# A change to a kernel

A Trainium2 kernel in raw Bass. Each change is traced through the code before it is run; then its result is given, and at the end why.

## The inputs

From the reference program:

~~~python
kernel_name = 'mk_seq_postln_d1_jaxref_r8_b17c87'
_drawn_inputs = setup_inputs
def setup_inputs(seed: int=0):
    np.random.seed(seed)
    _w = jnp.asarray
    def _L0_attn_setup():
        import jax, jax.numpy as jnp
        import numpy as np
        B, N, D = (8, 128, 512)
        H = 8
        HEAD_DIM = D // H
        E = HEAD_DIM // H
        key = jax.random.key(seed)
        ks = jax.random.split(key, 7)
        s = 0.02
        return {'x': jax.random.normal(ks[0], (B, N, D), dtype=jnp.float32), 'Wqk_w': jax.random.normal(ks[1], (2 * HEAD_DIM, D), dtype=jnp.float32) * s, 'Wqk_b': jnp.zeros((2 * HEAD_DIM,), dtype=jnp.float32), 'Wv_w': jax.random.normal(ks[2], (HEAD_DIM, D), dtype=jnp.float32) * s, 'Wv_b': jnp.zeros((HEAD_DIM,), dtype=jnp.float32), 'Wo_w': jax.random.normal(ks[3], (D, HEAD_DIM), dtype=jnp.float32) * s, 'Wo_b': jnp.zeros((D,), dtype=jnp.float32)}
    _L0_attn_in = _L0_attn_setup()
    def _L0_ffn_setup():
        import jax, jax.numpy as jnp
        import numpy as np
        H = 512
        I = 1792
        G = 128
        def dequant(q, s, g=G):
            O, In = q.shape
            return (q.reshape(O, In // g, g).astype(s.dtype) * s[:, :, None]).reshape(O, In)
        key = jax.random.key(seed)
        ks = jax.random.split(key, 7)
        x = jax.random.normal(ks[0], (2, 256, H), dtype=jnp.float32)
        def mk_qlinear(kq, ksc, out_d, in_d):
            q = jax.random.randint(kq, (out_d, in_d), -8, 8, dtype=jnp.int32)
            s = jax.random.uniform(ksc, (out_d, in_d // G), dtype=jnp.float32, minval=0.005, maxval=0.02)
            return (q, s)
        gate_q, gate_s = mk_qlinear(ks[1], ks[2], I, H)
        up_q, up_s = mk_qlinear(ks[3], ks[4], I, H)
        down_q, down_s = mk_qlinear(ks[5], ks[6], H, I)
        return {'x': x, 'gate_q': gate_q, 'gate_s': gate_s, 'up_q': up_q, 'up_s': up_s, 'down_q': down_q, 'down_s': down_s}
    _L0_ffn_in = _L0_ffn_setup()
    _d = {'L0_attn_x': _L0_attn_in['x'], 'L0_attn_Wqk_w': _L0_attn_in['Wqk_w'], 'L0_attn_Wqk_b': _L0_attn_in['Wqk_b'], 'L0_attn_Wv_w': _L0_attn_in['Wv_w'], 'L0_attn_Wv_b': _L0_attn_in['Wv_b'], 'L0_attn_Wo_w': _L0_attn_in['Wo_w'], 'L0_attn_Wo_b': _L0_attn_in['Wo_b'], 'L0_ffn_gate_q': _L0_ffn_in['gate_q'], 'L0_ffn_gate_s': _L0_ffn_in['gate_s'], 'L0_ffn_up_q': _L0_ffn_in['up_q'], 'L0_ffn_up_s': _L0_ffn_in['up_s'], 'L0_ffn_down_q': _L0_ffn_in['down_q'], 'L0_ffn_down_s': _L0_ffn_in['down_s']}
    _x0 = _d['L0_attn_x']
    _d['L0_attn_x'] = jax.random.normal(jax.random.fold_in(jax.random.key(seed), 1), (2, 1024, 512), dtype=_x0.dtype)
    del _x0
    return _d
def setup_inputs(seed=0):
    import zlib
    import numpy as np
    out = dict(_drawn_inputs(seed))
    spreads = {'L0_attn_Wqk_b': (0.0, 0.8), 'L0_attn_Wv_b': (0.0, 0.8), 'L0_attn_Wo_b': (0.0, 0.1)}
    factors = {'L0_attn_Wqk_w': 8.0, 'L0_attn_Wv_w': 8.0, 'L0_attn_Wo_w': 8.0}
    for name, (base, spread) in spreads.items():
        noise = np.random.default_rng([zlib.crc32(name.encode()), seed]).standard_normal(out[name].shape)
        drawn = base * np.exp(spread * noise) if base else spread * noise
        out[name] = jnp.asarray(drawn.astype(out[name].dtype))
    for name, factor in factors.items():
        out[name] = (out[name] * factor).astype(out[name].dtype)
    return out
~~~

## The kernel

This version passes the check below. Parts that the changes do not touch are left out, as marked.

~~~python
from contextlib import ExitStack
import numpy as np
import concourse.bass as bass
from concourse import mybir
ALU = mybir.AluOpType
ACT = mybir.ActivationFunctionType
F32 = mybir.dt.float32
F16 = mybir.dt.float16
BF16 = mybir.dt.bfloat16
I32 = mybir.dt.int32
AX = mybir.AxisListType
P = 128
B, N, D = 2, 1024, 512
T = B * N
H, E = 8, 8
HD = H * E
I = 1792
C = D // P
G = I // P
TB = 512
NB = T // TB
BT = TB // P
KT = N // P
SLOTS = 12
KR = SLOTS * E
MROW = 9 * E
VC = 32
HG = 4
NG = H // HG
STEPS = NG * KT
ALL = NB * STEPS
FG = HG * BT * 2
FIRST = NB * NG * FG
AHEAD = FG + 14
TILES = NB * G
LAG = 6
NM = LAG + 2
EPS = 1e-5
WSCALE = 1024.0
MINUS_ONES = float(np.array([0xBF80BF80], np.uint32).view(np.float32)[0])
def build(nc, x, xT, wqkT, bqk, wvT, bv, woT, gq, gs, uq, us, dq, ds, out):
    ctx = ExitStack()
    with ctx:
        def sb(name, shape, dt):
            return ctx.enter_context(nc.sbuf_tensor(name, shape, dt))
        def sem(name):
            return ctx.enter_context(nc.semaphore(name))
        stack = [sb(f"stack{b}", [P, 2, H * N], BF16) for b in range(B)]
        ks = [stack[b][0:KR, 0, :].rearrange("p (h n) -> p h n", h=H) for b in range(B)]
        qs = [stack[b][0:KR, 1, :].rearrange("p (k h n) -> p k h n", k=N // TB, h=H) for b in range(B)]
        wd = stack[0][:, :, 0:G * D].bitcast(F16).rearrange("p s (g n) -> p s g n", g=G)
        mparts = stack[1][:, 0, 0:2 * NM * TB].bitcast(F16).rearrange("p (s k n) -> p s k n", s=2, k=NM)
        yt = stack[1][:, 1, 0:2 * BT * TB].bitcast(F32).rearrange("p (t n) -> p t n", t=BT)
        arena = sb("arena", [P, NB, C * TB], F32)
# ... lines 55 to 96 left out
        ps = ctx.enter_context(nc.psum_tensor("ps", [P, 8, TB], F32))
        bank = [ps[:, k, :] for k in range(8)]
        AVB, GUB = 6, 4
        RING, TAIL_RING = (4, 5, 7), (0, 1, 2)
        ds_scaled = nc.dram_tensor("ds_scaled", [G, D], F32, kind="Internal").ap()
# ... lines 102 to 110 left out
        s_sds = sem("down_scales_multiplied")
        s_sdd = sem("down_scales_stored")
        s_dq = [sem(f"down_q_loaded{k}") for k in range(2)]
        s_dsb = [sem(f"down_scales_spread{k}") for k in range(2)]
        s_id = sem("identity_ready")
        s_fill = sem("stack_rows_filled")
        s_zero = sem("v_zeroed")
        s_const = sem("constants_set")
        s_proj = sem("projection_full")
        s_projr = sem("projection_read")
        s_vt = sem("v_transposed")
        s_vc = sem("v_placed")
        s_split = sem("qk_residual_ready")
        s_parts = sem("qk_parts_ready")
        s_stk = [sem(f"k_and_q_block0_stacked{b}") for b in range(B)]
        s_stp = sem("rest_of_k_stacked0")
        s_stq = [sem(f"q_block1_stacked{b}") for b in range(B)]
        s_rf = sem("ring_full")
        s_rr = {"dve": sem("ring_read_by_dve"), "act": sem("ring_read_by_act")}
        s_mxc = sem("maxima_combined")
        s_msp = sem("maxima_split")
        s_mrow = sem("max_parts_ready")
        s_mld = [sem(f"max_rows_in_stack{g}") for g in range(NG)]
        s_scf = sem("scores_full")
        s_exp = sem("exp_done")
        s_av = sem("av_step_done")
        s_ave = sem("av_evacuated")
        s_rec = sem("denominators_inverted")
        s_bn = sem("ln_stats_of_tile")
        s_st = sem("ln_mean_variance_ready")
        s_ve = sem("ln_variance_plus_eps")
        s_rstd = sem("ln_inverse_ready")
        s_x1 = sem("x1_ready")
        s_hi = sem("x1t_high_ready")
        s_lo = sem("x1t_low_ready")
# ... lines 146 to 155 left out
        s_mh = sem("inner_high_ready")
        s_ml = sem("inner_low_ready")
        s_dn = sem("down_tile_done")
        s_dnl = sem("down_last_bank_done")
        s_ye = sem("down_evacuated")
        s_y = sem("down_added")
        s_res = sem("result_ready")
        s_out = sem("output_stored")
        block = ctx.enter_context(nc.Block())
        def ring_at(n):
            first = [("first", AHEAD + 4 * n + j, 0) for j in range(4) if AHEAD + 4 * n + j < FIRST]
            other = []
            f, r = divmod(n + 3, KT)
            if r == 0 and f < NB * NG:
                other.append(("M", f, 0))
            f, r = divmod(n - 9, KT)
            if r == 0 and 0 <= f:
                other.append(("avT", f, 0))
            u, r = divmod(n - STEPS, STEPS)
            if 0 <= u < NB - 1:
                if r == 2:
# ... lines 177 to 179 left out
                if r in X1T_AT:
                    other.append(("x1T", u, X1T_AT.index(r)))
            return first[0:2] + other + first[2:4]
        WO_AT, X1T_AT = (4, 6, 7, 8), (12, 13, 14, 15)
        before = [("first", n, 0) for n in range(AHEAD)]
        before.insert(FG + 5, ("M", 0, 0))
        tail = [("avT", NB * NG - 1, 0), ("attT", NB - 1, 0)] + [("wo", NB - 1, k) for k in range(BT)] \
            + [None, None, None] + [("x1T", NB - 1, c) for c in range(C)]
        def tail_at(t, half):
            i = 2 * t + half
            return [tail[i]] if i < len(tail) and tail[i] else []
        ring_order = before + [use for n in range(ALL) for use in ring_at(n)]
        BEFORE_TAIL = len(ring_order)
        ring_order = ring_order + [use for use in tail if use]
        ring_index = {use: i for i, use in enumerate(ring_order)}
        def ring_bank(*use):
            i = ring_index[use]
            return bank[RING[i % 3] if i < BEFORE_TAIL else TAIL_RING[i % 3]]
        def ring_count(*use):
            return ring_index[use] + 1
        def reader(use):
            return "act" if use[0] in ("attT", "x1T") else "dve"
        read_counts = []
        for i, use in enumerate(ring_order):
            read_counts.append(1 + sum(reader(other) == reader(use) for other in ring_order[:i]))
        def wait_read(engine, *use):
            engine.wait_ge(s_rr[reader(use)], read_counts[ring_index[use]])
        def wait_ring_read(engine, end):
            for name in ("dve", "act"):
                engine.wait_ge(s_rr[name], sum(reader(use) == name for use in ring_order[:end]))
        def k_slot(engine, b, i, j, done):
            r = (3 * i + j) * E
            engine.dma_start(ks[b][r:r + E, :, :], part[j][HD:2 * HD, :]).then_inc(done, 16)
        def q_slot(engine, b, i, j, block):
            r = (3 * i + j) * E
            engine.dma_start(qs[b][r:r + E, block, :, :], part[i][0:HD, block * TB:(block + 1) * TB])\
                  .then_inc((s_stk, s_stq)[block][b], 16)
        @block.sync
        def _(sp):
            def load_xt(b):
                for k in range(2):
                    if b == 0 and k == 0:
                        sp.dma_start(wqk_s[:], wqkT).then_inc(s_wqk, 16)
                    for c in range(C):
                        q0 = (2 * b + k) * TB
                        sp.dma_start(xt[k][:, c, :], xT[c, :, q0:q0 + TB]).then_inc(s_xt[k][c], 16)
                    if b == 0 and k == 0:
                        sp.dma_start(bqk_s[:], bqk).then_inc(s_bqk, 16)
            load_xt(0)
            sp.dma_start(wv_s[:], wvT).then_inc(s_wv, 16)
            sp.dma_start(bv_s[:], bv).then_inc(s_wv, 16)
            sp.wait_ge(s_fill, 2)
            for i in range(3):
                sp.wait_ge(s_parts, i + 1)
                for j in range(3):
                    q_slot(sp, 0, i, j, 0)
            for j in range(3):
                sp.wait_ge(s_parts, 3 + j + 1)
                k_slot(sp, 0, 0, j, s_stk[0])
            sp.wait_ge(s_proj, 3)
            load_xt(1)
            for i in range(3):
                for j in range(3):
                    q_slot(sp, 0, i, j, 1)
            sp.dma_start(wo_s[:], woT).then_inc(s_wo, 16)
            def max_rows(f):
                u, g = divmod(f, NG)
                sp.wait_ge(s_mrow, f + 1)
                sp.wait_ge(s_rf, ring_count("first", (f + 1) * FG - 1, 0))
                b, k = divmod(u, N // TB)
                for i in range(3):
                    dst = qs[b][MROW + i:MROW + i + 1, k, g * HG:(g + 1) * HG, :]
                    sp.dma_start(dst, mp[:, f % 2, i, :]).then_inc(s_mld[g], 16)
            max_rows(0)
            sp.dma_start(gs_s[:], gs).then_inc(s_sc, 16)
            sp.dma_start(us_s[:], us).then_inc(s_sc, 16)
            sp.dma_start(sdr[:], ds).then_inc(s_sdr, 16)
            max_rows(1)
            sp.dma_start(x1[:, 0:8, :], x[0:8].rearrange("t p n -> p t n")).then_inc(s_x[0], 16)
            max_rows(2)
            max_rows(3)
            sp.wait_ge(s_stk[1], 16 * 18)
            sp.wait_ge(s_stq[1], 16 * 9)
            sp.wait_ge(s_vt, B)
            sp.dma_start(x1[:, 8:16, :], x[8:16].rearrange("t p n -> p t n")).then_inc(s_x[1], 16)
            for f in range(4, NB * NG):
                max_rows(f)
            for blk in range(NB - 1):
                sp.wait_ge(s_res, BT * (blk + 1))
                sp.dma_start(out[blk * BT:(blk + 1) * BT].rearrange("t p n -> p t n"),
                             x1[:, blk * BT:(blk + 1) * BT, :]).then_inc(s_out, 16)
            for t in range(T // P - BT, T // P):
                sp.wait_ge(s_res, t + 1)
                sp.dma_start(out[t], x1[:, t, :]).then_inc(s_out, 16)
            sp.wait_ge(s_out, 16 * (NB - 1 + BT))
        @block.gpsimd
        def _(pool):
            nc.gpsimd.memset(ident[:], 0.0).then_inc(s_id, 1)
# ... lines 278 to 281 left out
            def fill(b):
                for k, value in enumerate((MINUS_ONES, 0.0)):
                    if 2 * b + k:
                        pool.wait_ge(s_fill, 2 * b + k)
                    nc.gpsimd.memset(stack[b][64:96, k, :].bitcast(F32), value).then_inc(s_fill, 1)
            fill(0)
            def inverse(n, tiles=slice(0, BT)):
                pool.wait_ge(s_st, n + 1)
                nc.gpsimd.tensor_scalar(veps[:, tiles], mv[:, tiles, 1], EPS, None, ALU.add).then_inc(s_ve, 1)
                pool.wait_ge(s_ve, n + 1)
                nc.gpsimd.tensor_tensor(rstd[:, tiles], veps[:, tiles], mhalf[:, tiles], ALU.pow).then_inc(s_rstd, 1)
            def load_down(g):
                if g >= 2:
                    pool.wait_ge(s_w32, g - 1)
                pool.dma_start(dqs[:, g % 2, :], dq[g]).then_inc(s_dq[g % 2], 16)
                pool.dma_start(dsb[:, g % 2, :], ds_scaled[g:g + 1, :].to_broadcast([P, D])).then_inc(s_dsb[g % 2], 16)
            def down_weights(g):
                if g + 1 < G:
                    load_down(g + 1)
                pool.wait_ge(s_dq[g % 2], 16 * (g // 2 + 1))
                pool.wait_ge(s_dsb[g % 2], 16 * (g // 2 + 1))
                if g:
                    pool.wait_ge(s_wl, g)
                else:
                    pool.wait_ge(s_fill, 4)
                nc.gpsimd.tensor_tensor(w32[:], dqs[:, g % 2, :], dsb[:, g % 2, :], ALU.mult).then_inc(s_w32, 1)
                if g == 0:
                    pool.wait_ge(s_scf, 2 * ALL // B)
                pool.wait_ge(s_w32, g + 1)
                nc.gpsimd.tensor_copy(wd[:, 0, g, :], w32[:]).then_inc(s_wh, 1)
                pool.wait_ge(s_wh, g + 1)
                nc.gpsimd.tensor_tensor(wd[:, 1, g, :], w32[:], wd[:, 0, g, :], ALU.subtract).then_inc(s_wl, 1)
                pool.wait_ge(s_wl, g + 1)
            for j in range(3):
                pool.wait_ge(s_parts, 3 + j + 1)
                for i in (1, 2):
                    k_slot(pool, 0, i, j, s_stp)
            pool.wait_ge(s_stk[0], 16 * 12)
            pool.wait_ge(s_stp, 16 * 6)
            for c in range(C):
                pool.dma_start(wg[:, c, :], gq[c]).then_inc(s_gu, 16)
                pool.dma_start(wu[:, c, :], uq[c]).then_inc(s_gu, 16)
            fill(1)
            pool.wait_ge(s_fill, 4)
            pool.wait_ge(s_projr, 5)
            pool.wait_ge(s_stq[0], 16 * 9)
            nc.gpsimd.tensor_copy(part[0], qkf).then_inc(s_parts, 1)
            pool.wait_ge(s_parts, 7)
            nc.gpsimd.tensor_tensor(res1, qkf, part[0], ALU.subtract).then_inc(s_split, 1)
            pool.wait_ge(s_split, 3)
            nc.gpsimd.tensor_copy(part[1], res1).then_inc(s_parts, 1)
            pool.wait_ge(s_parts, 8)
            nc.gpsimd.tensor_tensor(part[2], res1, part[1], ALU.subtract).then_inc(s_parts, 1)
            pool.wait_ge(s_parts, 9)
            for i in range(3):
                for j in range(3):
                    k_slot(pool, 1, i, j, s_stk[1])
                    q_slot(pool, 1, i, j, 0)
            for i in range(3):
                for j in range(3):
                    q_slot(pool, 1, i, j, 1)
            pool.wait_ge(s_sds, 1)
            pool.dma_start(ds_scaled, sdr[:]).then_inc(s_sdd, 16)
            pool.wait_ge(s_sdd, 16)
            def x1_low(u, c):
                pool.wait_ge(s_hi, u * C + c + 1)
                wait_read(pool, "x1T", u, c)
                nc.gpsimd.tensor_tensor(x1t[u][:, 1, c, :], x32[:, c, :], x1t[u][:, 0, c, :], ALU.subtract)\
                  .then_inc(s_lo, 1)
            inverse(0)
            load_down(0)
            for c in range(C):
                x1_low(0, c)
            for g in range(G):
                down_weights(g)
                if g == 3:
# ... lines 358 to 365 left out
            def inner_low(t):
                pool.wait_ge(s_mh, t + 1)
                if t:
                    pool.wait_ge(s_ml, t)
                if t >= NM:
                    pool.wait_ge(s_dn, t - NM + 1)
                nc.gpsimd.tensor_tensor(mparts[:, 1, t % NM, :], sg[t % 2], mparts[:, 0, t % NM, :],
                                        ALU.subtract).then_inc(s_ml, 1)
            def sums(t):
                for acc, half, summed, done in ((ag, bg, s_gsum, 3), (au, bu, s_usum, 4)):
                    pool.wait_ge(s_gud, 4 * t + done)
                    nc.gpsimd.tensor_tensor(acc[t % 2], acc[t % 2], half[t % 2], ALU.add).then_inc(summed, 1)
            for t in range(TILES + 1):
                blk, i = divmod(t, G)
                if t == 3:
                    inverse(NB - 1)
                if t:
                    inner_low(t - 1)
                if t < TILES:
                    sums(t)
                for half in range(2):
                    for use in tail_at(t, half):
                        if use[0] == "x1T":
                            x1_low(*use[1:])
                if t < TILES and blk and i == G - 1:
                    inverse(NB + blk - 1)
                if blk and t < TILES and LAG <= i < LAG + BT:
# ... lines 393 to 399 left out
        def _(act):
            def project(b):
                for k in range(2):
                    act.wait_ge(s_proj, 3 * b + k + 1)
                    if b and k == 0:
                        act.wait_ge(s_parts, 6)
                    nc.scalar.activation(qkf[:, k * TB:(k + 1) * TB], bank[k], ACT.Identity, bias=bqk_s[:])\
                      .then_inc(s_projr, 1)
# ... lines 408 to 410 left out
                else:
                    act.wait_ge(s_wv, 32)
                nc.scalar.activation(vtmp, bank[2], ACT.Identity, bias=bv_s[:]).then_inc(s_projr, 1)
            def exps(n):
                for pair in range(2):
                    pi = 2 * n + pair
                    act.wait_ge(s_scf, pi + 1)
                    if n >= 2:
                        act.wait_ge(s_av, n - 1)
                    nc.scalar.activation(pbuf[:, pi % 4, :].rearrange("p (a n) -> p a n", a=2),
                                         ps[:, 2 * (pi % 2):2 * (pi % 2) + 2, :], ACT.Exp).then_inc(s_exp, 1)
            def av_out(f):
                act.wait_ge(s_av, (f + 1) * KT)
                if f >= 2:
                    act.wait_ge(s_rf, ring_count("avT", f - 2, 0))
                nc.scalar.activation(avt[:, f % 2, :], bank[AVB], ACT.Copy).then_inc(s_ave, 1)
            def x1_high(u, c):
                act.wait_ge(s_rf, ring_count("x1T", u, c))
                if u == 2:
                    act.wait_ge(s_av, 2 * STEPS)
                nc.scalar.activation(x1t[u][:, 0, c, :], ring_bank("x1T", u, c), ACT.Copy).then_inc(s_hi, 1)
                if u:
                    act.wait_ge(s_lo, C * (u - 1) + c + 1)
                nc.scalar.activation(x32[:, c, :], ring_bank("x1T", u, c), ACT.Copy).then_inc(s_rr["act"], 1)
            def att_out(u):
                act.wait_ge(s_rf, ring_count("attT", u, 0))
                nc.scalar.activation(attT[:], ring_bank("attT", u, 0)[0:KR, :], ACT.Copy).then_inc(s_rr["act"], 1)
            def ring_use(kind, u, k):
                if kind == "x1T":
                    x1_high(u, k)
                if kind == "attT":
                    att_out(u)
# ... lines 443 to 447 left out
            for n in range(ALL):
                exps(n)
                if n and n % KT == 0:
                    av_out(n // KT - 1)
                for use in ring_at(n):
                    ring_use(*use)
            av_out(NB * NG - 1)
            def silu(t):
                act.wait_ge(s_gsum, t + 1)
                if t >= 2:
                    act.wait_ge(s_ml, t - 1)
                nc.scalar.activation(sg[t % 2], ag[t % 2], ACT.Silu).then_inc(s_silu, 1)
            def inner_high(t):
                act.wait_ge(s_mul, t + 1)
                if t >= NM:
                    act.wait_ge(s_dn, t - NM + 1)
                nc.scalar.activation(mparts[:, 0, t % NM, :], sg[t % 2], ACT.Copy).then_inc(s_mh, 1)
            def down_out(k, blk):
                act.wait_ge(s_dn, G * (blk + 1))
                if blk:
                    act.wait_ge(s_y, BT * (blk - 1) + k + 1)
                nc.scalar.activation(yt[:, k, :], bank[k], ACT.Copy, scale=1.0 / WSCALE).then_inc(s_ye, 1)
            act.wait_ge(s_sc, 32)
            act.wait_ge(s_av, ALL)
            def scale_group(t, c):
                i = t % G
                for n, (dst, scl) in enumerate((((ag, bg)[c // 2], gs_s), ((au, bu)[c // 2], us_s))):
                    act.wait_ge(s_guf, 8 * t + 2 * c + n + 1)
                    if t >= 2:
                        act.wait_ge(((s_silu, s_mul), (s_gsum, s_usum))[c // 2][n], t - 1)
                    elif t == 1 and c:
                        act.wait_ge(s_w32, G)
                    nc.scalar.activation(dst[t % 2], bank[GUB + n], ACT.Copy, scale=scl[:, i, c:c + 1])\
                      .then_inc(s_a0, 1)
            for t in range(TILES + 1):
                blk, i = divmod(t, G)
                if t < TILES:
                    scale_group(t, 0)
                for use in tail_at(t, 0):
                    ring_use(*use)
                if t:
                    silu(t - 1)
                if t < TILES:
                    scale_group(t, 2)
                if t:
                    inner_high(t - 1)
                for use in tail_at(t, 1):
                    ring_use(*use)
                if t < TILES and blk and i == LAG - 1:
                    for k in range(BT):
                        down_out(k, blk - 1)
        @block.tensor
        def _(pe):
            def projections(b):
                def qk(k, c):
                    pe.wait_ge(s_xt[k][c], 16 * (b + 1))
                    if b and c == 0:
                        pe.wait_ge(s_projr, 3 * b)
                    mm = nc.tensor.matmul(bank[k], wqk_s[:, c, :], xt[k][:, c, :], start=(c == 0), stop=(c == C - 1))
                    if c == C - 1:
                        mm.then_inc(s_proj, 1)
                def v(c):
                    for k in range(2):
                        mm = nc.tensor.matmul(bank[2][k * HD:(k + 1) * HD, :], wv_s[:, c, :], xt[k][:, c, :],
                                              start=(c == 0), stop=(c == C - 1))
                    if c == C - 1:
                        mm.then_inc(s_proj, 1)
                def vt():
                    pe.wait_ge(s_projr, 3 * (b + 1))
                    if b:
                        pe.wait_ge(s_vc, 2 * b)
                    else:
                        pe.wait_ge(s_id, 2)
                    for t in range(BT):
                        mm = nc.tensor.transpose(bank[3][:, t * P:(t + 1) * P], vtmp[:, t * P:(t + 1) * P], ident[:])
                    mm.then_inc(s_vt, 1)
                return [(qk, k, c) for k in range(2) for c in range(C)] + [(v, c) for c in range(C)] + [(vt,)]
            def first_pass(n):
                u, r = divmod(n, H * BT * 2)
                h, r = divmod(r, BT * 2)
                qt, half = divmod(r, 2)
                b, k = divmod(u, N // TB)
                if n == 0:
                    pe.wait_ge(s_stk[0], 16 * 12)
                    pe.wait_ge(s_stp, 16 * 6)
                elif n % (4 * FG) == 0:
                    pe.wait_ge(s_stk[b], 16 * 18)
                elif n % (2 * FG) == 0:
                    pe.wait_ge(s_stq[b], 16 * 9)
                nc.tensor.matmul(ring_bank("first", n, 0), qs[b][:, k, h, qt * P:(qt + 1) * P],
                                 ks[b][:, h, half * TB:(half + 1) * TB], start=True, stop=True).then_inc(s_rf, 1)
            def ring_use(kind, u, k):
                if ring_index[kind, u, k] >= 3:
                    wait_read(pe, *ring_order[ring_index[kind, u, k] - 3])
                if (kind, u, k) == tail[0]:
                    pe.wait_ge(s_exp, 2 * ALL)
                dst = ring_bank(kind, u, k)
                if kind == "first":
                    first_pass(u)
                    return
                if kind == "M":
                    pe.wait_ge(s_mxc, u + 1)
                    mm = nc.tensor.transpose(dst[0:HG * BT, 0:P], mx[:, u % 2, :], ident[:])
                elif kind == "avT":
                    pe.wait_ge(s_ave, u + 1)
                    for t in range(BT):
                        mm = nc.tensor.transpose(dst[:, t * P:(t + 1) * P], avt[:, u % 2, t * P:(t + 1) * P], ident[:])
                elif kind == "attT":
                    wait_read(pe, "avT", NG * u + 1, 0)
                    for t in range(BT):
                        mm = nc.tensor.transpose(dst[0:KR, t * P:(t + 1) * P], att[:, t, :], ident[:])
                elif kind == "wo":
                    if k == 0:
                        pe.wait_ge(s_wo, 16)
                        wait_read(pe, "attT", u, 0)
                    mm = nc.tensor.matmul(dst, attT[:, k * P:(k + 1) * P], wo_s[:], start=True, stop=True)
                else:
                    pe.wait_ge(s_x1, u + 1)
                    for t in range(BT):
                        mm = nc.tensor.transpose(dst[:, t * P:(t + 1) * P], x1[:, u * BT + t, k * P:(k + 1) * P],
                                                 ident[:])
                mm.then_inc(s_rf, 1)
            def scores(n, pair):
                u, s = divmod(n, STEPS)
# ... lines 572 to 580 left out
                for j in range(2):
                    h = g * HG + 2 * pair + j
                    mm = nc.tensor.matmul(bank[2 * (pi % 2) + j], ks[b][:, h, kt * P:(kt + 1) * P],
                                          qs[b][:, k, h, :], start=True, stop=True)
                mm.then_inc(s_scf, 1)
            def av(n):
                u, s = divmod(n, STEPS)
# ... lines 588 to 590 left out
                if n == 0:
                    pe.wait_ge(s_vc, 2 * B)
                if kt == 0 and n:
                    pe.wait_ge(s_ave, n // KT)
                for j in range(HG):
                    mm = nc.tensor.matmul(bank[AVB][j * VC:(j + 1) * VC, :], vst[b][:, kt, g * HG + j, :],
                                          pbuf[:, (2 * n + j // 2) % 4, (j % 2) * TB:(j % 2 + 1) * TB],
                                          start=(kt == 0), stop=(kt == KT - 1))
                mm.then_inc(s_av, 1)
            def piece(p):
                p[0](*p[1:])
            pe.wait_ge(s_wqk, 16)
            for n, p in enumerate(projections(0)):
                if n == 2 * C:
                    pe.wait_ge(s_wv, 32)
                piece(p)
            later = projections(1)
            for n, use in enumerate(before):
                ring_use(*use)
                if n >= 8 and n % 2 and later:
                    piece(later.pop(0))
            for n in range(ALL):
# ... lines 613 to 619 left out
                    ring_use(*use)
                if n:
                    av(n - 1)
                for use in uses[max(1, len(uses) - late):]:
                    ring_use(*use)
            av(ALL - 1)
            def down(t):
                blk, i = divmod(t, G)
                pe.wait_ge(s_ml, t + 1)
                if t == 0:
                    pe.wait_ge(s_wl, G)
                    wait_ring_read(pe, len(ring_order))
                if i == 0 and blk:
                    pe.wait_ge(s_ye, BT * blk)
                for k in range(BT):
                    for n, (a, w) in enumerate(((0, 0), (0, 1), (1, 0))):
                        mm = nc.tensor.matmul(bank[k], mparts[:, a, t % NM, k * P:(k + 1) * P], wd[:, w, i, :],
                                              start=(i == 0 and n == 0), stop=(i == G - 1 and n == 2))
                    if t == TILES - 1:
                        mm.then_inc(s_dnl, 1)
                if t < TILES - 1:
                    mm.then_inc(s_dn, 1)
            pe.wait_ge(s_gu, 16 * 2 * C)
            wait_ring_read(pe, BEFORE_TAIL)
            for t in range(TILES + LAG):
                blk, i = divmod(t, G)
                if t < TILES and i == 0:
                    pe.wait_ge(s_hi, C * (blk + 1))
                    pe.wait_ge(s_lo, C * (blk + 1))
                if t < TILES:
                    for j in range(8):
                        c, n = divmod(j, 2)
                        w = (wg, wu)[n]
                        if j >= 4 or t:
                            pe.wait_ge((s_a0, s_gud)[c % 2], 4 * t + 2 * (c // 2) + n - 1)
                        elif j == AVB - GUB:
                            pe.wait_ge(s_ave, NB * NG)
                        for a in range(2):
                            mm = nc.tensor.matmul(bank[GUB + j % 4], w[:, c, i * P:(i + 1) * P], x1t[blk][:, a, c, :],
                                                  start=(a == 0), stop=(a == 1))
                        mm.then_inc(s_guf, 1)
                        if j in (2, 6):
                            for use in tail_at(t, j // 4):
                                ring_use(*use)
                if t >= LAG:
                    down(t - LAG)
        @block.vector
        def _(dve):
            nc.vector.memset(mhalf[:], -0.5).then_inc(s_const, 1)
            nc.vector.memset(att[:], 0.0).then_inc(s_zero, 1)
            nc.vector.memset(arena[:, 2:4, :], 0.0).then_inc(s_zero, 1)
            dve.wait_ge(s_zero, 2)
            nc.vector.memset(att[:, :, HD:HD + 1], 1.0)
            for b in range(B):
                nc.vector.memset(vst[b][:, :, :, E:E + 1], float(HD) ** 0.5)
            def split(k):
                cols = slice(k * TB, (k + 1) * TB)
                dve.wait_ge(s_projr, k + 1)
                nc.vector.tensor_copy(part[0][:, cols], qkf[:, cols]).then_inc(s_parts, 1)
                dve.wait_ge(s_parts, 3 * k + 1)
                nc.vector.tensor_tensor(res1[:, cols], qkf[:, cols], part[0][:, cols], ALU.subtract)\
                  .then_inc(s_split, 1)
                dve.wait_ge(s_split, k + 1)
                nc.vector.tensor_copy(part[1][:, cols], res1[:, cols]).then_inc(s_parts, 1)
                dve.wait_ge(s_parts, 3 * k + 2)
                nc.vector.tensor_tensor(part[2][:, cols], res1[:, cols], part[1][:, cols], ALU.subtract)\
                  .then_inc(s_parts, 1)
            def place_v(b):
                dve.wait_ge(s_vt, b + 1)
                for k in range(2):
                    src = bank[3].rearrange("p (t k h e) -> p t k h e", t=BT, k=2, h=H)[:, :, k, :, :]
                    nc.vector.tensor_copy(vst[b][:, k * BT:(k + 1) * BT, :, 0:E], src).then_inc(s_vc, 1)
            def reduce(n):
                f, r = divmod(n, HG * BT * 2)
                qh, half = divmod(r, 2)
                dve.wait_ge(s_rf, ring_count("first", n, 0))
                nc.vector.tensor_reduce(mxh[:, f % 2, qh, half:half + 1], ring_bank("first", n, 0), AX.X, ALU.max)\
                  .then_inc(s_rr["dve"], 1)
            def combine(f):
                wait_read(dve, "first", (f + 1) * FG - 1, 0)
                if f >= 2:
                    dve.wait_ge(s_rf, ring_count("M", f - 2, 0))
                nc.vector.tensor_tensor(mx[:, f % 2, :], mxh[:, f % 2, :, 0], mxh[:, f % 2, :, 1], ALU.max)\
                  .then_inc(s_mxc, 1)
# ... lines 704 to 718 left out
            def normalise(f):
                dve.wait_ge(s_rf, ring_count("avT", f, 0))
                g = f % NG
                src = ring_bank("avT", f, 0).rearrange("p (t h v) -> p t h v", t=BT, h=HG)
                nc.vector.reciprocal(rec[:], src[:, :, :, E]).then_inc(s_rec, 1)
                dve.wait_ge(s_rec, f + 1)
                dst = att[:, :, g * HG * E:(g + 1) * HG * E].rearrange("p t (h e) -> p t h e", h=HG)
                nc.vector.tensor_tensor(dst, src[:, :, :, 0:E], rec[:].unsqueeze(3).to_broadcast([P, BT, HG, E]),
                                        ALU.mult).then_inc(s_rr["dve"], 1)
            def add_attention(u, t):
                dve.wait_ge(s_rf, ring_count("wo", u, t))
                if t == 0:
                    dve.wait_ge(s_x[u * TB // N], 16)
                x1_t = x1[:, u * BT + t, :]
                nc.vector.tensor_tensor(x1_t, ring_bank("wo", u, t), x1_t, ALU.add).then_inc(s_rr["dve"], 1)
                wait_read(dve, "wo", u, t)
                nc.vector.bn_stats(st[:, t, :], x1_t).then_inc(s_bn, 1)
            def mean_variance(n):
                dve.wait_ge(s_bn, BT * (n + 1))
                for t in range(BT):
                    op = nc.vector.bn_aggr(mv[:, t, :], st[:, t, :])
                op.then_inc(s_st, 1)
            def apply(n, done):
                blk = n % NB
                dve.wait_ge(s_rstd, n + 1)
                for t in range(BT):
                    x1_t = x1[:, blk * BT + t, :]
                    op = nc.vector.tensor_scalar(x1_t, x1_t, mv[:, t, 0:1], rstd[:, t:t + 1], ALU.subtract, ALU.mult)
                    if done is s_res:
                        op.then_inc(s_res, 1)
                if done is not s_res:
                    op.then_inc(done, 1)
            split(0)
            split(1)
            place_v(0)
            def ring_use(kind, u, k):
                if kind == "first":
                    reduce(u)
                    if (u + 1) % FG == 0:
                        combine(u // FG)
                elif kind == "M":
                    split_max(u)
                elif kind == "avT":
                    normalise(u)
                elif kind == "wo":
                    add_attention(u, k)
            for n, use in enumerate(before):
                ring_use(*use)
                if n == AHEAD - 2:
                    place_v(1)
            for n in range(ALL):
                for use in ring_at(n):
                    ring_use(*use)
                if n == 12:
                    dve.wait_ge(s_sdr, 16)
                    nc.vector.tensor_scalar(sdr[:], sdr[:], WSCALE, None, ALU.mult).then_inc(s_sds, 1)
                if n > STEPS and n % STEPS == 8:
                    mean_variance(n // STEPS - 1)
                if n > STEPS and n % STEPS == 10:
                    apply(n // STEPS - 1, s_x1)
            def product(t):
                dve.wait_ge(s_silu, t + 1)
                dve.wait_ge(s_usum, t + 1)
                nc.vector.tensor_tensor(sg[t % 2], sg[t % 2], au[t % 2], ALU.mult).then_inc(s_mul, 1)
            def stats(blk, t):
                dve.wait_ge(s_y, BT * blk + t + 1)
                nc.vector.bn_stats(st[:, t, :], x1[:, blk * BT + t, :]).then_inc(s_bn, 1)
            for t in range(TILES + 1):
                blk, i = divmod(t, G)
                for c in (1, 3):
                    for n, (acc, scl) in enumerate((((ag, bg)[c // 2], gs_s), ((au, bu)[c // 2], us_s))):
                        if t < TILES:
                            dve.wait_ge(s_guf, 8 * t + 2 * c + n + 1)
                            dve.wait_ge(s_a0, 4 * t + c + n)
                            nc.vector.scalar_tensor_tensor(out=acc[t % 2], in0=bank[GUB + 2 + n],
                                                           scalar=scl[:, i, c:c + 1], in1=acc[t % 2],
                                                           op0=ALU.mult, op1=ALU.add).then_inc(s_gud, 1)
                    for use in tail_at(t, c // 2):
                        ring_use(*use)
                    if c == 1 and t:
                        product(t - 1)
                if t == 2:
                    mean_variance(NB - 1)
                if t == 3:
                    apply(NB - 1, s_x1)
                if t < TILES and blk and LAG + 3 <= i < LAG + 3 + BT:
                    stats(blk - 1, i - LAG - 3)
                if t < TILES and blk and i == LAG + 2 + BT:
                    mean_variance(NB + blk - 1)
                if blk >= 2 and i == 0:
                    apply(NB + blk - 2, s_res)
            for k in range(BT):
                n = (NB - 1) * BT + k
                dve.wait_ge(s_dnl, k + 1)
                nc.vector.scalar_tensor_tensor(out=x1[:, n, :], in0=bank[k], scalar=1.0 / WSCALE, in1=x1[:, n, :],
                                               op0=ALU.mult, op1=ALU.add).then_inc(s_y, 1)
                stats(NB - 1, k)
                dve.wait_ge(s_bn, BT * (2 * NB - 1) + k + 1)
                nc.vector.bn_aggr(mv[:, k, :], st[:, k, :]).then_inc(s_st, 1)
            for k in range(BT):
                x1_t = x1[:, (NB - 1) * BT + k, :]
                dve.wait_ge(s_rstd, 2 * NB + k)
                nc.vector.tensor_scalar(x1_t, x1_t, mv[:, k, 0:1], rstd[:, k:k + 1], ALU.subtract, ALU.mult)\
                  .then_inc(s_res, 1)
def kernel(L0_attn_x, L0_attn_Wqk_w, L0_attn_Wqk_b, L0_attn_Wv_w, L0_attn_Wv_b, L0_attn_Wo_w, L0_attn_Wo_b,
           L0_ffn_gate_q, L0_ffn_gate_s, L0_ffn_up_q, L0_ffn_up_s, L0_ffn_down_q, L0_ffn_down_s):
# ... lines 825 to 851 left out
    args = [nc.dram_tensor(name, a.shape, mybir.dt.from_np(a.dtype), kind="ExternalInput").ap()
            for name, a in arrays.items()]
    out = nc.dram_tensor("out", (T // P, P, D), F32, kind="ExternalOutput").ap()
# ... lines 855 to 858 left out
~~~

## The check

Each version is built for the chip and then run in the instruction-level simulator with its race detector on. The run must end, and the outputs must be finite and agree with the reference within bounds. A version can fail by a data race, a semaphore race, a deadlock, NaN or inf, wrong values, a read of memory that it has not written, or a refusal by the build. The simulator fills memory that was never written with NaN and refuses most reads of bytes that still belong to an earlier tile.

## Change 1, to the kernel above

~~~diff
--- before.py
+++ after.py
@@ -34,6 +34,7 @@
 AHEAD = FG + 14
 TILES = NB * G
 LAG = 6
+LAST = 3
 NM = LAG + 2
 EPS = 1e-5
 WSCALE = 1024.0
@@ -123,7 +124,7 @@
         s_split = sem("qk_residual_ready")
         s_parts = sem("qk_parts_ready")
         s_stk = [sem(f"k_and_q_block0_stacked{b}") for b in range(B)]
-        s_stp = sem("rest_of_k_stacked0")
+        s_stp = sem("rest_stacked0")
         s_stq = [sem(f"q_block1_stacked{b}") for b in range(B)]
         s_rf = sem("ring_full")
         s_rr = {"dve": sem("ring_read_by_dve"), "act": sem("ring_read_by_act")}
@@ -210,10 +211,10 @@
         def k_slot(engine, b, i, j, done):
             r = (3 * i + j) * E
             engine.dma_start(ks[b][r:r + E, :, :], part[j][HD:2 * HD, :]).then_inc(done, 16)
-        def q_slot(engine, b, i, j, block):
+        def q_slot(engine, b, i, j, block, done):
             r = (3 * i + j) * E
             engine.dma_start(qs[b][r:r + E, block, :, :], part[i][0:HD, block * TB:(block + 1) * TB])\
-                  .then_inc((s_stk, s_stq)[block][b], 16)
+                  .then_inc(done, 16)
         @block.sync
         def _(sp):
             def load_xt(b):
@@ -231,16 +232,17 @@
             sp.wait_ge(s_fill, 2)
             for i in range(3):
                 sp.wait_ge(s_parts, i + 1)
-                for j in range(3):
-                    q_slot(sp, 0, i, j, 0)
+                for j in range(2):
+                    q_slot(sp, 0, i, j, 0, s_stk[0])
             for j in range(3):
                 sp.wait_ge(s_parts, 3 + j + 1)
-                k_slot(sp, 0, 0, j, s_stk[0])
+                for i in range(2):
+                    k_slot(sp, 0, i, j, s_stk[0])
             sp.wait_ge(s_proj, 3)
             load_xt(1)
             for i in range(3):
                 for j in range(3):
-                    q_slot(sp, 0, i, j, 1)
+                    q_slot(sp, 0, i, j, 1, s_stq[0])
             sp.dma_start(wo_s[:], woT).then_inc(s_wo, 16)
             def max_rows(f):
                 u, g = divmod(f, NG)
@@ -312,10 +314,13 @@
                 pool.wait_ge(s_wh, g + 1)
                 nc.gpsimd.tensor_tensor(wd[:, 1, g, :], w32[:], wd[:, 0, g, :], ALU.subtract).then_inc(s_wl, 1)
                 pool.wait_ge(s_wl, g + 1)
+            pool.wait_ge(s_fill, 2)
+            for i in range(3):
+                pool.wait_ge(s_parts, i + 1)
+                q_slot(pool, 0, i, 2, 0, s_stp)
             for j in range(3):
                 pool.wait_ge(s_parts, 3 + j + 1)
-                for i in (1, 2):
-                    k_slot(pool, 0, i, j, s_stp)
+                k_slot(pool, 0, 2, j, s_stp)
             pool.wait_ge(s_stk[0], 16 * 12)
             pool.wait_ge(s_stp, 16 * 6)
             for c in range(C):
@@ -336,10 +341,10 @@
             for i in range(3):
                 for j in range(3):
                     k_slot(pool, 1, i, j, s_stk[1])
-                    q_slot(pool, 1, i, j, 0)
+                    q_slot(pool, 1, i, j, 0, s_stk[1])
             for i in range(3):
                 for j in range(3):
-                    q_slot(pool, 1, i, j, 1)
+                    q_slot(pool, 1, i, j, 1, s_stq[1])
             pool.wait_ge(s_sds, 1)
             pool.dma_start(ds_scaled, sdr[:]).then_inc(s_sdd, 16)
             pool.wait_ge(s_sdd, 16)
@@ -483,6 +488,9 @@
                 blk, i = divmod(t, G)
                 if t < TILES:
                     scale_group(t, 0)
+                if t < TILES and blk and i == LAG:
+                    down_out(2, blk - 1)
+                    down_out(3, blk - 1)
                 for use in tail_at(t, 0):
                     ring_use(*use)
                 if t:
@@ -494,8 +502,8 @@
                 for use in tail_at(t, 1):
                     ring_use(*use)
                 if t < TILES and blk and i == LAG - 1:
-                    for k in range(BT):
-                        down_out(k, blk - 1)
+                    down_out(0, blk - 1)
+                    down_out(1, blk - 1)
         @block.tensor
         def _(pe):
             def projections(b):
@@ -632,13 +640,14 @@
                 if i == 0 and blk:
                     pe.wait_ge(s_ye, BT * blk)
                 for k in range(BT):
-                    for n, (a, w) in enumerate(((0, 0), (0, 1), (1, 0))):
-                        mm = nc.tensor.matmul(bank[k], mparts[:, a, t % NM, k * P:(k + 1) * P], wd[:, w, i, :],
-                                              start=(i == 0 and n == 0), stop=(i == G - 1 and n == 2))
-                    if t == TILES - 1:
-                        mm.then_inc(s_dnl, 1)
-                if t < TILES - 1:
-                    mm.then_inc(s_dn, 1)
+                    mm = down_bank(t, k)
+                mm.then_inc(s_dn, 1)
+            def down_bank(t, k):
+                i = t % G
+                for n, (a, w) in enumerate(((0, 0), (0, 1), (1, 0))):
+                    mm = nc.tensor.matmul(bank[k], mparts[:, a, t % NM, k * P:(k + 1) * P], wd[:, w, i, :],
+                                          start=(i == 0 and n == 0), stop=(i == G - 1 and n == 2))
+                return mm
             pe.wait_ge(s_gu, 16 * 2 * C)
             wait_ring_read(pe, BEFORE_TAIL)
             for t in range(TILES + LAG):
@@ -661,8 +670,13 @@
                         if j in (2, 6):
                             for use in tail_at(t, j // 4):
                                 ring_use(*use)
-                if t >= LAG:
+                if LAG <= t < TILES + LAG - LAST:
                     down(t - LAG)
+            pe.wait_ge(s_ml, TILES)
+            for k in range(BT):
+                for t in range(TILES - LAST, TILES):
+                    mm = down_bank(t, k)
+                mm.then_inc(s_dnl, 1)
         @block.vector
         def _(dve):
             nc.vector.memset(mhalf[:], -0.5).then_inc(s_const, 1)
@@ -738,15 +752,15 @@
                 for t in range(BT):
                     op = nc.vector.bn_aggr(mv[:, t, :], st[:, t, :])
                 op.then_inc(s_st, 1)
-            def apply(n, done):
+            def apply(n, done, tiles=range(BT)):
                 blk = n % NB
                 dve.wait_ge(s_rstd, n + 1)
-                for t in range(BT):
+                for t in tiles:
                     x1_t = x1[:, blk * BT + t, :]
                     op = nc.vector.tensor_scalar(x1_t, x1_t, mv[:, t, 0:1], rstd[:, t:t + 1], ALU.subtract, ALU.mult)
                     if done is s_res:
                         op.then_inc(s_res, 1)
-                if done is not s_res:
+                if done is not s_res and t == BT - 1:
                     op.then_inc(done, 1)
             split(0)
             split(1)
@@ -774,8 +788,9 @@
                     nc.vector.tensor_scalar(sdr[:], sdr[:], WSCALE, None, ALU.mult).then_inc(s_sds, 1)
                 if n > STEPS and n % STEPS == 8:
                     mean_variance(n // STEPS - 1)
-                if n > STEPS and n % STEPS == 10:
-                    apply(n // STEPS - 1, s_x1)
+                if n > STEPS and n % STEPS in (10, 11):
+                    half = n % STEPS - 10
+                    apply(n // STEPS - 1, s_x1, range(2 * half, 2 * half + 2))
             def product(t):
                 dve.wait_ge(s_silu, t + 1)
                 dve.wait_ge(s_usum, t + 1)
~~~

### Trace

1. The hunks, in order.
   - `LAST = 3` is new; `s_stp` only changes its name string.
   - `q_slot` takes its semaphore as an argument.
   - SP now copies q slots j=0,1 and k slots i=0,1 of batch 0. Pool copies q slots j=2 and k slots i=2, counted on `s_stp`, after a new `s_fill` wait.
   - Batch 1 and block 1 calls name `s_stk[1]`, `s_stq[0]` and `s_stq[1]`.
   - ACT splits the four `down_out` calls: 0,1 at `i == LAG - 1`, and 2,3 in the next trip (banks 0-3, `yt`, `s_ye`).
   - PE moves three matmuls into `down_bank`. The last three tiles run bank by bank after the loop (`s_dn`, `s_dnl`, `mparts`).
   - DVE `apply` runs in two halves at remainders 10 and 11 (`x1`, `s_x1`).

2. Stack counts. SP puts 3·2 q and 3·2 k increments on `s_stk[0]`: 12, or 192. Pool puts 3 q and 3 k on `s_stp`: 6, or 96. The waits are `16 * 12` and `16 * 6` in both `first_pass` and Pool. Each equals its full total, so no partial DMA count can meet it early. The Trainium skill's page "DMA: Bandwidth & Descriptors" says only the full count means the data landed, and the full count is what is asked.

3. Coverage. The q pairs (i,j) are j=0,1 from SP and j=2 from Pool: nine. The k pairs are i=0,1 from SP and i=2 from Pool: nine. Rows are `(3*i+j)*E`, so 0 to 71 are each written once per half. Batch 1 still has 9+9 on `s_stk[1]`, matching `16 * 18`, and 9 on `s_stq[1]`.

4. Could a Pool copy land before a fill? Slot i=2, j=2 starts at row 64, inside the filled 64:96. Pool now has `pool.wait_ge(s_fill, 2)` ahead of both its q and k copies, and `fill(0)` gives both increments. SP's block 0 q slots and its k slots go no further than row 63, and it holds the same wait.

5. Are the parts ready? Pool q slot i waits `s_parts` i+1. DVE's `split(0)` raises 1,2,3 after parts 0,1,2 in columns 0:512. The k slots wait 3+j+1, after `split(1)` finished part j, so both halves of the 1024 columns exist. SP's order (q, then k) uses the same counts.

6. Does anything overwrite `part` under the moved reads? Pool writes batch 1's `part[0]` after `s_stk[0]` 192, `s_stp` 96 and `s_stq[0]` 144. All batch 0 copies are inside these totals. Pool's earlier stop at `s_parts` 1 needs ACT `project` and DVE `split`, and before them PE's projections and SP's loads. `fill(0)` and the visible identity memset stand ahead of it, so no printed wait closes a cycle. Lines 278-281, before these copies, are left out and are unchanged.

7. ACT `down_out`, first trip blk=1. At t=19 (i=5), calls 0 and 1 wait `s_dn` 14. PE's `down(13)` runs at its t=19 and gives it. At t=20 ACT runs `scale_group(20, 0)`, then calls 2 and 3 with the same count. PE at t=20 first issues gate/up, then `down(14)` waits `s_ye` 4.
   Does PE block ACT before ACT reaches calls 2 and 3? ACT needs `s_guf` 161 and 162, from j=0,1 of t=20. PE's j=0 waits `s_a0` 79 = 4·20-1, and j=1 waits 80; both come from ACT's t=19. They precede `down(14)`, so there is no cycle.
   PE j=4,5 wait `s_a0` 81 and 82, raised by `scale_group(20, 0)` before the moved calls.

8. Are banks 2 and 3 protected while their reads are later? `down(14)` with start flags waits for `s_ye` 4, all four ACT reads, before touching any of banks 0-3. Gate/up uses banks 4-7. The PSUM page forbids two engines in one bank and quadrant at once; this wait and the `s_dn` wait keep PE and ACT apart.

9. `yt` reuse, middle trip blk=2: `down_out(k, 1)` waits `s_y` k+1, at most 4. Pool adds those four at i=6..9 of blk 1, long earlier. The Pool add itself (lines 393-399) is left out. Whether it waits for one or all four of `s_ye`, ACT's calls 2 and 3 need only `s_dn` and older `s_y`, so neither form closes a loop. ACT's `inner_high(19)` still follows these calls, and nothing they await needs it: `down(13)` asks for `s_ml` 14 only. At blk=3, t=47/48, the count is `s_dn` 42, supplied by `down(41)` at PE's t=47.

10. PE's tail. The guard is 6 <= t < 59, so `down` covers tiles 0 to 52, raising `s_dn` to 53. Does any reader now starve? `inner_high(55)` and `inner_low(55)` ask 55-8+1 = 48. The largest `down_out` wait is 42. Both are below 53.
    Tiles 53, 54, 55 follow for each bank.

11. Operands of the tail: `pe.wait_ge(s_ml, TILES)` asks 56, and `inner_low` runs for 0..55. `s_ml` follows `s_mh` for the high half too. Slots are 53%8=5, 6 and 7, and no tile above 55 reuses them.
    Start is true only for i=0. Here i=11, 12, 13, so accumulation continues in bank k with no clearing, and stop falls at i=13, n=2. Each bank carries one group, so interleaving by bank leaves its `has_written` bits alone.

12. Name and increments: `down_bank` is defined before the loop that calls `down`. It returns the last matmul, so `mm` is bound. `s_dnl` goes up after tile 55 of bank k, four times. DVE waits k+1 and reads bank k while PE writes k+1 or later: distinct banks. The TensorE page says matmuls complete in program order, so the increment covers tiles 53 and 54 too. DVE's own count `s_y` reaches 12 earlier, through `stats(2, 3)`, before its final increments.

13. `apply` halves. STEPS=16. At n=26, half 0 handles tiles 0,1 and raises nothing, since t ends at 1. At n=27, half 1 handles 2,3 and raises `s_x1` to 1. Remainders 10 and 11 of n=42,43 give u=1, and 58,59 give u=2. n=10,11 are excluded by `n > STEPS`. `apply(NB - 1, s_x1)` keeps all four tiles, and the `s_res` form still increments per tile.

14. Can PE need `s_x1` before DVE can reach it? `x1T` begins at remainder 12, n=28. DVE must first serve `ring_at(27)`, whose uses precede `x1T` in `ring_order`, so PE has issued them before it stops. `split_max` and part of `ring_at` are left out, but neither changed.

15. Values between the halves: `mv` is next written by `mean_variance` at n=40. `rstd` is rewritten only after that raises `s_st` to 2, behind both halves on DVE's strict FIFO queue. The uses at remainder 11 are `first` reductions, which write only `mxh`. Tiles 0,1 finish ahead of the op for tile 3, whose increment PE awaits.

16. Weighing. All semaphore totals match their waits. The riskiest new access is the late ACT read of banks 2 and 3, next to PE's restart of those banks; `pe.wait_ge(s_ye, BT * blk)` closes it. The tail reads of `mparts` are closed by `pe.wait_ge(s_ml, TILES)`. The remaining doubt lies in the left-out Pool lines. The forecast is a pass.

Verdict before the run: it passes the check (chance of passing: 93 in 100).

### Result

The version passed the check.

## Why change 1 passed

A near version failed with a data race:

~~~text
RaceCondition: Single-core race (core 0)
WRITE(stack0) without proper synchronization with prior op WRITE(stack0) which is Pool instruction #9, but this WRITE is only synchronized with Pool instructions through #8. The current op is SDMA packets on SWDGE queue 0 (qPoolDynamic) engines 0,1,2,3,4,5,6,7 (#2 on engine 0).
Prior Instruction I-175 :  PL Memset wait:S[stack_rows_filled]>=1 out=[dt.float32@stack0_set+528384:[[8192, 32], [1, 4096]]] mode=Const constant=0  update:S[stack_rows_filled]++1
[cut]
~~~

From that version to this one:

~~~diff
--- before.py
+++ after.py
@@ -315,4 +315,5 @@
                 nc.gpsimd.tensor_tensor(wd[:, 1, g, :], w32[:], wd[:, 0, g, :], ALU.subtract).then_inc(s_wl, 1)
                 pool.wait_ge(s_wl, g + 1)
+            pool.wait_ge(s_fill, 2)
             for i in range(3):
                 pool.wait_ge(s_parts, i + 1)
@@ -752,13 +753,13 @@
                     op = nc.vector.bn_aggr(mv[:, t, :], st[:, t, :])
                 op.then_inc(s_st, 1)
-            def apply(n, done):
+            def apply(n, done, tiles=range(BT)):
                 blk = n % NB
                 dve.wait_ge(s_rstd, n + 1)
-                for t in range(BT):
+                for t in tiles:
                     x1_t = x1[:, blk * BT + t, :]
                     op = nc.vector.tensor_scalar(x1_t, x1_t, mv[:, t, 0:1], rstd[:, t:t + 1], ALU.subtract, ALU.mult)
                     if done is s_res:
                         op.then_inc(s_res, 1)
-                if done is not s_res:
+                if done is not s_res and t == BT - 1:
                     op.then_inc(done, 1)
             split(0)
@@ -788,6 +789,7 @@
                 if n > STEPS and n % STEPS == 8:
                     mean_variance(n // STEPS - 1)
-                if n > STEPS and n % STEPS == 10:
-                    apply(n // STEPS - 1, s_x1)
+                if n > STEPS and n % STEPS in (10, 11):
+                    half = n % STEPS - 10
+                    apply(n // STEPS - 1, s_x1, range(2 * half, 2 * half + 2))
             def product(t):
                 dve.wait_ge(s_silu, t + 1)
~~~

The easiest place to break is the moved q slot with i=2, j=2. `r = (3 * i + j) * E` gives 64, so Pool's DMA writes rows 64 to 71 of `stack[0]`, plane 1. Pool's own memset of `stack[b][64:96, k, :]` fills that same region.

The line `pool.wait_ge(s_fill, 2)` keeps it right. It stands before the copies, and the second fill memset raises `s_fill` to 2. The near version lacks it. Its message names that pair: `PL Memset wait:S[stack_rows_filled]>=1`, Pool instruction #9, constant 0, against SDMA packets on `qPoolDynamic` synchronized only through #8. The offset 528384 is 64·8192 + 4096, which is plane 1 at partition 64.

The rule comes from the message: issuing a DMA from Pool's queue does not order it behind Pool's earlier memset; a semaphore wait or an explicit drain must.

In the starting kernel batch 0's q slots were on SP, behind `sp.wait_ge(s_fill, 2)`. Pool's k slot at row 64 wrote only plane 0, whose memset was already covered by the wait for 1 inside `fill(0)`. Only the q slot needs the count of 2.

The other two near-version hunks split `apply`. Their absence plays no part in the message, and `s_x1` still rises once, after tile 3. The pass shows nothing about a chip; that was not run.

The trace in hindsight. The forecast was right. Step 4 decided it: it asked whether a Pool copy could land before a fill, found slot i=2, j=2 at row 64, and closed on the new wait. It did not separate the planes, although the near version's message names the second memset alone, the one on plane 1.

The recounts hold: 192 and 96 on the stack semaphores, 14 and 42 for `s_dn`, 161/162 for `s_guf`, 53 against a largest need of 48, and `apply` halves at n=26/27, 42/43 and 58/59.

Step 6 leaned on left-out lines 278-281, step 9 on 393-399, and step 14 on the partly left-out `ring_at` and `split_max`. The pass settles these doubts for the simulator only.

To carry over. When DMA copies move to another engine's queue, carry their waits along, and check each copy's rows and plane against memsets that the new engine itself issued; an earlier wait inside a helper may cover only the first of two fills.
